# Perceiver layer: cross-attention, selective state-space scan, quantized gated feed-forward

A Trainium2 kernel in raw Bass, and a series of changes to it. Each change is traced through the code, then its result is given.

The kernel takes 128 sequences in 8 blocks of 512 tokens, and each phase overlaps up to three blocks: attention and projections for block `j`, the state-space scan for `j - 1`, and the output projection with the feed-forward for `j - 2`. Phases 0, 1, 8 and 9 are unrolled, and the six between them run in a `Fori` loop of two phases per trip. Every compute engine walks the same `slots` order, with 32 scan chunks per block. For each chunk Pool writes the input product into one of three `state` buffers, VectorE scans it in place, and the tensor engine sums it into `acc`. Hand-placed semaphores order all of this: `reach` waits for a number of posts counted over all blocks so far.

## The inputs

The reference program's inputs, by name, type and shape:

~~~text
x: float32 [128, 32, 256]
ctx_1024: float32 [128, 257, 256]
L0_xattn_Wq: float32 [256, 256]
L0_xattn_bq: float32 [256]
L0_xattn_Wk: float32 [256, 256]
L0_xattn_bk: float32 [256]
L0_xattn_Wv: float32 [256, 256]
L0_xattn_bv: float32 [256]
L0_xattn_Wo: float32 [256, 256]
L0_xattn_bo: float32 [256]
L0_attn_in_w: float32 [512, 256]
L0_attn_in_b: float32 [512]
L0_attn_conv_w: float32 [512, 1, 3]
L0_attn_conv_b: float32 [512]
L0_attn_x_proj_w: float32 [80, 512]
L0_attn_x_proj_b: float32 [80]
L0_attn_dt_w: float32 [512, 64]
L0_attn_dt_b: float32 [512]
L0_attn_A_log: float32 [512, 16]
L0_attn_D_param: float32 [512]
L0_attn_out_w: float32 [256, 512]
L0_attn_out_b: float32 [256]
L0_ffn_w_gate: float32 [1024, 256]
L0_ffn_w_up: float32 [1024, 256]
L0_ffn_w_down: float32 [256, 1024]
~~~

## The kernel

This version passes the check below. Parts that the changes do not touch are left out, as marked.

~~~python
import concourse.bass as bass
from concourse import mybir
from contextlib import ExitStack
SEQS, LEN, DIM, KEYS = 128, 32, 256, 257
INNER, STATES, RANK, HIDDEN = 512, 16, 64, 1024
P = 128
BLOCKS = 8
TOK = SEQS * LEN // BLOCKS
BSEQ = SEQS // BLOCKS
GROUPS = TOK // P
GSEQ = P // LEN
HALVES = DIM // P
TILES = INNER // P
KT = HIDDEN // P
CHUNK = 2
CPT = STATES // CHUNK
SLOTS = TILES * CPT
BG = 4
EPS = 1e-5
MAGIC = 12582912.0
SCALE = DIM ** -0.5
XROWS = RANK + STATES
PAIRED = (1, 4, 7)
DT_BANK = (4, 5, 2, 3)
CAP = 60.0
AGENDA = {
# ... lines 27 to 55 left out
POST_STEPS = {"y_last", "out_proj", "x2", "round_x", "xq_turn", "up", "round_h", "down"}
def perceiver_layer(nc, t, out):
    f32, bf16 = mybir.dt.float32, mybir.dt.bfloat16
    ALU, ACT, AX = mybir.AluOpType, mybir.ActivationFunctionType, mybir.AxisListType
    ctx = ExitStack()
    with ctx:
        def sb(name, shape, dt=f32):
            return ctx.enter_context(nc.sbuf_tensor(name, shape, dt))
        per_block = {}
        def sem(name, per):
            s = ctx.enter_context(nc.semaphore(name))
            per_block[id(s)] = (s, per)
            return s
        def reach(eng, s, block, count):
            value = block * per_block[id(s)][1] + count
            if not isinstance(value, int) or value > 0:
                eng.wait_ge(s, value)
        def after(eng, s, block, g):
            if g or isinstance(block, int):
                reach(eng, s, block, g)
        ident = sb("ident", [P, P])
        ident_b = sb("ident_b", [P, P], bf16)
        own_seq = sb("own_seq", [P, GSEQ])
        qk_w = sb("qk_w", [P, HALVES, DIM])
        vo_w = sb("vo_w", [P, HALVES, DIM])
        o_w = sb("o_w", [P, HALVES, DIM])
# ... lines 82 to 99 left out
        magic = sb("magic", [P, 1])
        pw = sb("pw", [P, GROUPS])
        res = [sb(f"res{i}", [P, GROUPS, DIM]) for i in range(2)]
        u = [sb(f"u{i}", [P, TILES, TOK]) for i in range(2)]
# ... lines 104 to 131 left out
        hq_t = sb("hq_t", [P, KT, P], bf16)
        raw = [sb(f"raw{k}", [P, GROUPS, 6]) for k in range(3)]
        mv = [sb(f"mv{k}", [P, GROUPS, 2]) for k in range(3)]
        ve = [sb(f"ve{k}", [P, GROUPS]) for k in range(3)]
        rstd = [sb(f"rstd{k}", [P, GROUPS]) for k in range(3)]
# ... lines 137 to 146 left out
        au = sb("au", [P, GROUPS])
        hm = sb("hm", [P, GROUPS])
        ht = sb("ht", [P, GROUPS])
        hr = sb("hr", [P, GROUPS])
        sh = sb("sh", [P, GROUPS])
        beta = sb("beta", [P, GROUPS])
        wait_v = sb("wait_v", [P, 1])
        wait_p = sb("wait_p", [P, 1])
        hs = sb("hs", [P, GROUPS])
        hs127 = sb("hs127", [P, GROUPS])
        acc = ctx.enter_context(nc.psum_tensor("acc", [P, 2, TOK], f32))
        bank = ctx.enter_context(nc.psum_tensor("bank", [P, 6, TOK], f32))
        turned = [bank[:, 4 + i, :].bitcast(bf16) for i in range(2)]
        stage = brep[:, :, :].rearrange("p n t -> p (n t)")
# ... lines 161 to 256 left out
        block = ctx.enter_context(nc.Block())
        def slots(pre, scan, post):
            for slot in range(SLOTS):
                if scan:
                    yield "chunk", slot
                for step, g in AGENDA.get(slot, []):
                    in_post = step in POST_STEPS or (step, g) == ("norm", 2)
                    if post if in_post else pre:
                        yield step, g
        def phases(phase, eng):
            phase(0, 0, True, False, False)
            phase(1, 1, True, True, False)
            with eng.Fori(1, BLOCKS // 2) as i:
                phase(2 * i, 0, True, True, True)
                phase(2 * i + 1, 1, True, True, True)
            phase(BLOCKS, 0, False, True, True)
            phase(BLOCKS + 1, 1, False, False, True)
        def last_pre(j):
            return min(j - 1, BLOCKS - 1) if isinstance(j, int) else j - 1
        @block.sync
        def _(sp):
            sp.dma_start(ident[:, :], t["ident"]).then_inc(w_loaded, 16)
            sp.dma_start(own_seq[:, :], t["own_seq"]).then_inc(w_loaded, 16)
            sp.dma_start(wq_s, t["Wq"]).then_inc(w_loaded, 16)
            sp.dma_start(wk_s, t["Wk"]).then_inc(w_loaded, 16)
# ... lines 282 to 297 left out
            sp.dma_start(ffn_f[3], t["w_downT1"]).then_inc(f_loaded, 16)
            def phase(j, par, pre, scan, post):
                if pre:
                    def load_keys_t(g):
                        if g >= 2:
                            reach(sp, scores_done, j, g - 1)
                        else:
                            reach(sp, scores_done, j - 1, g + 3)
                        sp.dma_start(keys_t[g % 2][:, :, :, :], t["keys_t"][j * GROUPS + g])\
                            .then_inc(keys_t_loaded[g % 2], 16)
                    def load_keys_n(g):
                        reach(sp, z_done, j, g)
                        sp.dma_start(keys_n[:, :, :, :], t["keys_n"][j * GROUPS + g]).then_inc(keys_n_loaded, 16)
                        sp.dma_start(keys_l[:, :], t["keys_l"][j * GROUPS + g]).then_inc(keys_n_loaded, 16)
                    load_keys_t(0)
                    load_keys_t(1)
                    load_keys_n(0)
                if post:
                    reach(sp, out_ready, j - 2, GROUPS)
                    sp.dma_start(out[j - 2], res[par][:, :, :]).then_inc(out_stored, 16)
                if pre:
                    reach(sp, out_stored, j - 2, 16)
                    sp.dma_start(res[par][:, :, :], t["x"][j]).then_inc(x_loaded, 16)
                    load_keys_t(2)
                    load_keys_n(1)
                    load_keys_t(3)
                    load_keys_n(2)
                    load_keys_n(3)
                    reach(sp, x_dbl_ready, j, 1)
                    for i in range(BG):
                        reach(sp, b_loaded[i], j - 1, 16)
                    sp.dma_start(t["b_scratch"], x_dbl[RANK:XROWS, :]).then_inc(b_stored, 16)
                    reach(sp, b_stored, j, 16)
                    if isinstance(j, int) and j == 0:
                        sp.wait_ge(w_ready, 1)
                    n = STATES // BG
                    for i in range(BG):
                        reach(sp, input_ready, j - 1, SLOTS - CPT + (i + 1) * n // CHUNK)
                        sp.dma_start(brep[:, i * n:(i + 1) * n, :],
                                     t["b_scratch"][i * n:(i + 1) * n, :].partition_broadcast(P))\
                            .then_inc(b_loaded[i], 16)
            phases(phase, sp)
            sp.wait_ge(out_stored, 16 * BLOCKS)
        @block.gpsimd
        def _(pool):
            nc.gpsimd.memset(ones, 1.0).then_inc(prep_p, 1)
            nc.gpsimd.memset(eps4[:, :], EPS).then_inc(prep_p, 1)
            nc.gpsimd.memset(magic[:, :], MAGIC).then_inc(prep_p, 1)
            nc.gpsimd.memset(pw[:, :], -0.5).then_inc(prep_p, 1)
            for i in range(2):
                nc.gpsimd.memset(h_pad[i][:, :, :], 0.0).then_inc(prep_p, 1)
                nc.gpsimd.memset(decay[i][:, :, :, :], 0.0).then_inc(prep_p, 1)
            pool.wait_ge(prep_p, 8)
            pool.wait_ge(w_ready, 1)
            def phase(j, par, pre, scan, post):
                b, s, f = j, j - 1, j - 2
                def norm(k, block_, src, dst):
                    reach(pool, moments_ready[k], block_, GROUPS)
                    nc.gpsimd.tensor_tensor(ve[k][:, :], mv[k][:, :, 1], eps4[:, :], ALU.add).then_inc(var_ready[k], 1)
                    reach(pool, var_ready[k], block_, 1)
                    nc.gpsimd.tensor_tensor(rstd[k][:, :], ve[k][:, :], pw[:, :], ALU.pow).then_inc(rstd_ready[k], 1)
                    reach(pool, rstd_ready[k], block_, 1)
                    nc.gpsimd.tensor_tensor(wait_p[:, :], pw[:, 0:1], pw[:, 0:1], ALU.add)
                    for g in range(GROUPS):
                        nc.gpsimd.tensor_scalar(dst[:, g, :], src[:, g, :], mv[k][:, g, 0:1], rstd[k][:, g:g + 1],
                                                ALU.subtract, ALU.mult).then_inc(xn_ready[k], 1)
                for step, g in slots(pre, scan, post):
                    if step == "chunk":
                        m, c = divmod(g, CPT)
                        if c == 0:
                            reach(pool, w_done, s, m + 1)
                        if m == 0:
                            reach(pool, b_loaded[c * CHUNK * BG // STATES], s, 16)
                        reach(pool, summed, s, g - 2 if g >= 2 else g - 1)
                        nc.gpsimd.tensor_tensor(
                            state[g % 3][:, :, :],
                            w[:, m, :].unsqueeze(1).to_broadcast((P, CHUNK, TOK)),
                            brep[:, c * CHUNK:(c + 1) * CHUNK, :], ALU.mult).then_inc(input_ready, 1)
                    elif (step, g) == ("norm", 2):
                        norm(2, f, res[par], xn3)
                    elif step == "norm":
                        if g == 0:
                            reach(pool, turned_done[1], b - 1, HALVES)
                        norm(g, b, res[par], xn)
                        reach(pool, xn_ready[g], b, GROUPS)
                        row = vo_row if g == 0 else ob_row
                        nc.gpsimd.tensor_tensor(res[par][:, :, :], res[par][:, :, :],
                                                row[:, :].unsqueeze(1).to_broadcast((P, GROUPS, DIM)),
                                                ALU.add).then_inc(res_biased[g], 1)
                    elif step == "score":
                        reach(pool, probs_ready, b, g + 1)
                        if g >= 1:
                            reach(pool, p_turned, b, g)
                        nc.gpsimd.tensor_tensor(p_last[:, :], own_seq[:, :],
                                                probs[g % 2][:, KEYS - 1:KEYS].to_broadcast((P, GSEQ)),
                                                ALU.mult).then_inc(p_last_ready, 1)
            phases(phase, pool)
        @block.scalar
        def _(act):
            act.wait_ge(w_loaded, 16 * 18)
            nc.scalar.activation(neg_a[:, :, :], neg_a[:, :, :], ACT.Exp).then_inc(prep_a, 1)
# ... lines 399 to 402 left out
            def phase(j, par, pre, scan, post):
                b, s, f = j, j - 1, j - 2
                for step, g in slots(pre, scan, post):
# ... lines 406 to 421 left out
                    elif step == "xq_turn":
                        reach(act, xq_turned, f, 1)
                        nc.scalar.activation(xq_t[:, :, :].rearrange("p h t -> p (h t)"), turned[1],
                                             ACT.Copy).then_inc(xq_t_ready, 1)
                    elif step == "up":
                        reach(act, gate_done, f, g + 1)
                        after(act, h_scaled, f, g)
                        nc.scalar.activation(sg[:, :], bank[:, 0:2, :].rearrange("p a t -> p (a t)"), ACT.Tanh,
                                             scale=ag[:, g:g + 1]).then_inc(gate_tanh, 1)
                    elif step == "round_h":
                        reach(act, hscale_ready, f, g + 1)
                        nc.scalar.activation(hid[:, :], hid[:, :], ACT.Identity, bias=magic[:, 0:1],
                                             scale=sh[:, g:g + 1]).then_inc(h_scaled, 1)
                    elif step == "down":
                        reach(act, hq_turned, f, g + 1)
                        after(act, down_done, f, g)
                        nc.scalar.activation(hq_t[:, :, :].rearrange("p k t -> p (k t)"), turned[0],
                                             ACT.Copy).then_inc(hq_t_ready, 1)
                    elif step == "turn":
                        for h in range(HALVES):
                            reach(act, turned_done[g], b, h + 1)
                            nc.scalar.activation(xn_t[:, h, :], bank[:, h, :], ACT.Copy).then_inc(xn_t_ready[g], 1)
# ... lines 444 to 448 left out
                    elif step == "score":
                        reach(act, scores_done, b, g + 1)
                        reach(act, ebias_ready, b, g + 1)
                        if g >= 2:
                            reach(act, p_turned, b, g - 1)
                            reach(act, p_last_ready, b, g - 1)
                        nc.scalar.activation(probs[g % 2][:, :], bank[:, 2 + g % 2, 0:KEYS], ACT.Exp,
                                             bias=ebias[:, g:g + 1], scale=SCALE,
                                             accum_out=esum[:, g:g + 1]).then_inc(probs_ready, 1)
# ... lines 458 to 483 left out
                    elif step == "silu":
                        for h in range(2):
                            reach(act, conv_done, b, 4 * h + 4)
                            if h:
                                reach(act, u_ready, b, 1)
                            nc.scalar.activation(tanh_u[:, :, :], u[par][:, 2 * h:2 * h + 2, :], ACT.Tanh).then_inc(tanh_done, 1)
                    elif step == "x_proj":
                        reach(act, xp_done, b, 1)
# ... lines 492 to 502 left out
        def _(dve):
            link_count = [0]
            def link(ins):
                link_count[0] += 1
                ins.then_inc(prep_v, 1)
                dve.wait_ge(prep_v, link_count[0])
# ... lines 509 to 520 left out
            link(nc.vector.tensor_reduce(sums[:, 2:3], ffn_f[2], AX.X, ALU.add, apply_absolute_value=True))
            link(nc.vector.tensor_reduce(inv_s[:, 0:1], ffn_f[3], AX.X, ALU.add, apply_absolute_value=True))
            link(nc.vector.tensor_tensor(sums[:, 2:3], sums[:, 2:3], inv_s[:, 0:1], ALU.add))
            dve.wait_ge(prep_mm, 1)
            nc.vector.tensor_copy(qk_w[:, :, :].rearrange("p h d -> p (h d)"), bank[:, 0, :])
# ... lines 526 to 528 left out
            nc.vector.tensor_copy(kb_row[:, :], bank[:, 3, 0:DIM])
            link(nc.vector.tensor_tensor(vo_row[:, :], bank[:, 4, 0:DIM], vo_row[:, :], ALU.add))
            dve.wait_ge(prep_mm, 2)
            link(nc.vector.tensor_scalar(ffn_s[:, :], bank[:, 5, 0:3], 1.0 / (HIDDEN * DIM), 1e-5, ALU.mult, ALU.max))
# ... lines 533 to 537 left out
            for i, q, n in parts:
                link(nc.vector.tensor_scalar(ffn_f[i], ffn_f[i], inv_s[:, n:n + 1], MAGIC, ALU.mult, ALU.add))
                link(nc.vector.tensor_scalar(ffn_f[i], ffn_f[i], MAGIC, 1.0, ALU.subtract, ALU.min))
                link(nc.vector.tensor_scalar(q, ffn_f[i], -1.0, None, ALU.max))
            nc.vector.tensor_scalar(ffn_s[:, :], ffn_s[:, :], 1.0 / 127.0, None, ALU.mult).then_inc(w_ready, 1)
            dve.wait_ge(w_ready, 1)
            dve.wait_ge(prep_a, 2)
            def phase(j, par, pre, scan, post):
                b, s, f = j, j - 1, j - 2
                def stats(k, block_):
                    for i in range(GROUPS):
                        nc.vector.bn_stats(raw[k][:, i, :], res[par][:, i, :]).then_inc(stats_done[k], 1)
                    reach(dve, stats_done[k], block_, GROUPS)
                    nc.vector.memset(wait_v[:, :], 0.0)
                    for i in range(GROUPS):
                        nc.vector.bn_aggr(mv[k][:, i, :], raw[k][:, i, :]).then_inc(moments_ready[k], 1)
                for step, g in slots(pre, scan, post):
                    if step == "chunk":
                        m, c = divmod(g, CPT)
                        reach(dve, decay_ready, s, g + 1)
                        reach(dve, input_ready, s, g + 1)
                        st = state[g % 3][:, :, :]
                        flat = st.rearrange("p c t -> p (c t)")
                        nc.vector.tensor_tensor_scan(flat, decay[g % 2][:, :, :, :].rearrange("p c q l -> p (c q l)"),
                                                     flat, 0.0, ALU.mult, ALU.add).then_inc(scan_done, 1)
                        if c in PAIRED:
                            reach(dve, scan_done, s, g + 1)
                            nc.vector.tensor_tensor(st[:, 0, :], st[:, 0, :], st[:, 1, :], ALU.add).then_inc(paired, 1)
                        if c == 1 and m:
                            done = m - 1
                            reach(dve, summed, s, (done + 1) * CPT)
                            reach(dve, mixed, s - 1, 2)
                            nc.vector.scalar_tensor_tensor(y[:, done, :], u[1 - par][:, done, :],
                                                           cols[:, D_SKIP, done:done + 1], acc[:, done % 2, :],
                                                           ALU.mult, ALU.add).then_inc(y_ready, 1)
                    elif step == "x2":
                        reach(dve, mixed, f, g + 1)
                        r = res[par][:, 2 * g:2 * g + 2, :].rearrange("p g d -> p (g d)")
                        nc.vector.tensor_tensor(r, bank[:, 4 + g, :], r, ALU.add).then_inc(x2_ready, 1)
                    elif (step, g) == ("norm", 2):
                        reach(dve, x2_ready, f, 2)
                        stats(2, f)
                        reach(dve, xn_ready[2], f, GROUPS)
                        nc.vector.tensor_reduce(amx[:, :], xn3[:, :, :], AX.X, ALU.max, apply_absolute_value=True)\
                            .then_inc(xmax_done, 1)
                        reach(dve, xmax_done, f, 1)
                        nc.vector.tensor_scalar(amx[:, :], amx[:, :], 1e-5, None, ALU.max).then_inc(xclip_done, 1)
                        reach(dve, xclip_done, f, 1)
                        nc.vector.reciprocal(iax[:, :], amx[:, :]).then_inc(xinv_done, 1)
                        nc.vector.tensor_scalar(ag[:, :], amx[:, :], ffn_s[:, 0:1], 0.5, ALU.mult, ALU.mult)\
                            .then_inc(alphas_ready, 1)
                        nc.vector.tensor_scalar(au[:, :], amx[:, :], ffn_s[:, 1:2], None, ALU.mult)\
                            .then_inc(alphas_ready, 1)
                        reach(dve, xinv_done, f, 1)
                        nc.vector.tensor_scalar(sx[:, :], iax[:, :], 127.0, None, ALU.mult).then_inc(alphas_ready, 1)
                        reach(dve, alphas_ready, f, 2)
                        nc.vector.tensor_tensor(hs[:, :], ag[:, :], au[:, :], ALU.mult).then_inc(alphas_ready, 1)
# ... lines 595 to 601 left out
                    elif step == "up":
                        reach(dve, gate_tanh, f, g + 1)
                        nc.vector.scalar_tensor_tensor(sg[:, :], sg[:, :], 1.0,
                                                       bank[:, 0:2, :].rearrange("p a t -> p (a t)"),
                                                       ALU.add, ALU.mult).then_inc(gated, 1)
                        reach(dve, gated, f, g + 1)
                        reach(dve, up_done, f, g + 1)
                        after(dve, hq_ready, f, g)
                        nc.vector.tensor_tensor(hid[:, :], sg[:, :], bank[:, 2:4, :].rearrange("p a t -> p (a t)"),
                                                ALU.mult).then_inc(hid_ready, 1)
                        reach(dve, hid_ready, f, g + 1)
                        nc.vector.tensor_reduce(hm[:, g:g + 1], hid[:, :], AX.X, ALU.max, apply_absolute_value=True)\
                            .then_inc(hmax_done, 1)
                        reach(dve, hmax_done, f, g + 1)
# ... lines 616 to 618 left out
                        nc.vector.reciprocal(hr[:, g:g + 1], ht[:, g:g + 1]).then_inc(hinv_done, 1)
                        nc.vector.tensor_scalar(beta[:, g:g + 1], ht[:, g:g + 1], ffn_s[:, 2:3], None, ALU.mult)\
                            .then_inc(beta_ready, 1)
                        reach(dve, hinv_done, f, g + 1)
                        nc.vector.tensor_scalar(sh[:, g:g + 1], hr[:, g:g + 1], hs127[:, g:g + 1], None,
                                                ALU.mult).then_inc(hscale_ready, 1)
                    elif step == "round_h":
                        reach(dve, h_scaled, f, g + 1)
                        after(dve, hq_turned, f, g)
                        nc.vector.tensor_scalar(hq[:, :], hid[:, :], MAGIC, 127.0, ALU.subtract, ALU.min)\
                            .then_inc(hq_ready, 1)
                    elif step == "down":
                        reach(dve, down_done, f, g + 1)
                        reach(dve, beta_ready, f, g + 1)
                        nc.vector.scalar_tensor_tensor(res[par][:, g, :], bank[:, 5, 0:DIM], beta[:, g:g + 1],
                                                       res[par][:, g, :], ALU.mult, ALU.add).then_inc(out_ready, 1)
                    elif step == "y_last":
                        reach(dve, summed, f, SLOTS)
                        nc.vector.scalar_tensor_tensor(y[:, TILES - 1, :], u[par][:, TILES - 1, :],
                                                       cols[:, D_SKIP, TILES - 1:TILES], acc[:, 1, :],
                                                       ALU.mult, ALU.add).then_inc(y_ready, 1)
                    elif step == "norm":
                        if g == 0:
                            reach(dve, x_loaded, b, 16)
                        else:
                            reach(dve, x1_ready, b, 2)
                        stats(g, b)
                        if g == 0:
                            reach(dve, xn_ready[0], b, GROUPS)
                            for i in range(GROUPS):
                                reach(dve, kb_part, b, i)
                                nc.vector.scalar_tensor_tensor(junk[:, :], xn[:, i, :], 1.0, kb_row[:, :],
                                                               ALU.mult, ALU.mult, accum_out=kb[:, i:i + 1])\
                                    .then_inc(kb_part, 1)
                            reach(dve, kb_part, b, GROUPS)
                            nc.vector.tensor_scalar(kb[:, :], kb[:, :], kb_const[:, 0:1], None, ALU.add)\
                                .then_inc(kb_ready, 1)
                            reach(dve, kb_ready, b, 1)
                    elif step == "score":
                        reach(dve, scores_done, b, g + 1)
                        one = slice(g, g + 1)
                        nc.vector.tensor_reduce(mx[:, one], bank[:, 2 + g % 2, 0:KEYS], AX.X, ALU.max)\
                            .then_inc(max_done, 1)
                        reach(dve, max_done, b, g + 1)
                        nc.vector.tensor_scalar(nmx[:, one], mx[:, one], kb[:, one], -SCALE, ALU.add, ALU.mult)\
                            .then_inc(nmax_done, 1)
                        reach(dve, nmax_done, b, g + 1)
                        nc.vector.scalar_tensor_tensor(ebias[:, one], kb[:, one], SCALE, nmx[:, one],
                                                       ALU.mult, ALU.add).then_inc(ebias_ready, 1)
                    elif step == "attend":
                        reach(dve, probs_ready, b, g + 1)
                        nc.vector.reciprocal(rsum[:, g:g + 1], esum[:, g:g + 1]).then_inc(rsum_ready, 1)
                    elif step == "x1":
                        for h in range(2):
# ... lines 673 to 675 left out
                            r = res[par][:, 2 * h:2 * h + 2, :].rearrange("p g d -> p (g d)")
                            nc.vector.tensor_tensor(r, bank[:, 2 + h, :], r, ALU.add).then_inc(x1_ready, 1)
                    elif step == "mix_in":
                        ug = u[par][:, g, :].rearrange("p (q l) -> p q l", l=LEN)
                        reach(dve, h_ready, b, g + 1)
                        for i, (tap, at) in enumerate(((TAP0, 0), (TAP2, 2))):
                            reach(dve, conv_done, b, 2 * g + i)
                            nc.vector.scalar_tensor_tensor(ug, h_pad[g % 2][:, :, at:at + LEN], cols[:, tap, g:g + 1],
                                                           ug, ALU.mult, ALU.add).then_inc(conv_done, 1)
                    elif step == "silu":
                        for h in range(2):
                            reach(dve, tanh_done, b, h + 1)
                            uh = u[par][:, 2 * h:2 * h + 2, :].rearrange("p m t -> p (m t)")
                            nc.vector.scalar_tensor_tensor(uh, tanh_u[:, :, :].rearrange("p m t -> p (m t)"), 1.0, uh,
                                                           ALU.add, ALU.mult).then_inc(u_ready, 1)
                    elif step == "delta":
                        lo, hi = (0, 3) if g == 0 else (3, 4)
                        for m in range(lo, hi):
                            reach(dve, dt_done, b, m + 1)
                            reach(dve, input_ready, s, (m + 1) * CPT)
                            nc.vector.tensor_scalar(w[:, m, :], bank[:, DT_BANK[m], :], cols[:, DT_B, m:m + 1],
                                                    CAP, ALU.add, ALU.min).then_inc(capped, 1)
                        reach(dve, log_ready, b, g + 1)
                        for m in range(lo, hi):
                            reach(dve, decay_ready, s, (m + 1) * CPT)
                            nc.vector.scalar_tensor_tensor(delta[:, m, :], bank[:, DT_BANK[m], :],
                                                           cols[:, DT_B, m:m + 1], w[:, m, :],
                                                           ALU.add, ALU.max).then_inc(delta_ready, 1)
                        for m in range(lo, hi):
                            reach(dve, delta_ready, b, m + 1)
# ... lines 706 to 709 left out
        def _(pe):
            def mm(o, l, r, first=True, last=True):
                return nc.tensor.matmul(o, l, r, start=first, stop=last)
            pe.wait_ge(w_loaded, 16 * 18)
# ... lines 714 to 732 left out
            def phase(j, par, pre, scan, post):
                b, s, f = j, j - 1, j - 2
                before = last_pre(j)
                for step, g in slots(pre, scan, post):
                    if step == "chunk":
# ... lines 738 to 741 left out
                        if pair:
                            reach(pe, paired, s, m * len(PAIRED) + PAIRED.index(c) + 1)
                        else:
                            reach(pe, scan_done, s, g + 1)
                        for i in range(1 if pair else CHUNK):
                            last = mm(acc[:, m % 2, :], ident[:, :], state[g % 3][:, i, :],
                                      c == 0 and i == 0, c == CPT - 1 and (pair or i == CHUNK - 1))
                        last.then_inc(summed, 1)
                    elif step == "out_proj":
                        if g == 0:
                            reach(pe, y_ready, f, TILES)
                            reach(pe, delta_ready, before, TILES)
                            if isinstance(j, int):
                                reach(pe, out_ready, f - 1, GROUPS)
                        for m in range(TILES):
                            last = mm(bank[:, 4 + g // 2, (g % 2) * DIM:(g % 2 + 1) * DIM],
                                      y[:, m, g * P:(g + 1) * P], out_w[:, m, :], m == 0, m == TILES - 1)
                        if g % 2:
                            last.then_inc(mixed, 1)
                    elif step == "xq_turn":
                        reach(pe, xq_ready, f, 1)
# ... lines 763 to 766 left out
                                                           xq[:, i, h * P:(h + 1) * P], ident_b[:, :])
                        last.then_inc(xq_turned, 1)
                    elif step == "up":
                        if g == 0:
                            reach(pe, xq_t_ready, f, 1)
                            reach(pe, delta_ready, before, TILES)
                        after(pe, gated, f, g)
                        for wt, at, signal in ((gate_q, 0, gate_done), (up_q, 2, up_done)):
                            if at:
                                after(pe, hid_ready, f, g)
                            for c in range(2):
                                for h in range(HALVES):
                                    last = mm(bank[:, at + c, :], xq_t[:, h, g * P:(g + 1) * P],
                                              wt[:, h, c * 512:(c + 1) * 512], h == 0, h == HALVES - 1)
                            last.then_inc(signal, 1)
                    elif step == "down":
                        reach(pe, hq_ready, f, g + 1)
                        if g == 0:
                            reach(pe, x2_ready, f, 1)
                        after(pe, hq_t_ready, f, g)
                        for k in range(KT):
                            last = nc.tensor.transpose(turned[0][:, k * P:(k + 1) * P], hq[:, k * P:(k + 1) * P],
                                                       ident_b[:, :])
                        last.then_inc(hq_turned, 1)
                        reach(pe, hq_t_ready, f, g + 1)
                        reach(pe, xq_t_ready, f, 1)
                        after(pe, out_ready, f, g)
                        for k in range(KT):
                            last = mm(bank[:, 5, 0:DIM], hq_t[:, k, :], down_q[:, k, :], k == 0, k == KT - 1)
                        last.then_inc(down_done, 1)
                    elif step == "turn":
                        reach(pe, xn_ready[g], b, GROUPS)
                        if g == 0:
                            reach(pe, gated, f, GROUPS)
                            reach(pe, xn_t_ready[1], b - 1, HALVES)
                        else:
                            reach(pe, z_t_ready, b, HALVES)
                        for h in range(HALVES):
# ... lines 805 to 829 left out
                    elif step == "attend":
# ... lines 831 to 838 left out
                        for k in range(2):
                            nc.tensor.transpose(bank[:, 4, k * P:(k + 1) * P], probs[g % 2][:, k * P:(k + 1) * P],
                                                ident[:, :])
                        mm(bank[0:GSEQ, 4, 2 * P:3 * P], p_last[:, :], ident[:, :]).then_inc(p_turned, 1)
                        reach(pe, p_t_ready, b, g + 1)
                        reach(pe, keys_n_loaded, b, 32 * (g + 1))
# ... lines 845 to 897 left out
            phases(phase, pe)
def _layouts(a):
    import numpy as np
    g = SEQS // GSEQ
    c = a["ctx_1024"].reshape(g, GSEQ, KEYS, DIM)
    def rows(m, parts):
        return m.reshape(parts, P, -1).transpose(1, 0, 2)
    def col(v):
        return v.reshape(TILES, P).T
    conv = a["L0_attn_conv_w"].reshape(INNER, 3)
# ... lines 908 to 932 left out
def kernel(**inputs):
# ... lines 934 to 939 left out
    t = {k: nc.dram_tensor(f"in_{k}", v.shape, mybir.dt.from_np(v.dtype), kind="ExternalInput").ap()
         for k, v in laid.items()}
    t["b_scratch"] = nc.dram_tensor("b_scratch", (STATES, TOK), f32).ap()
    out = nc.dram_tensor("out", (BLOCKS, P, GROUPS, DIM), f32, kind="ExternalOutput").ap()
# ... lines 944 to 947 left out
~~~

## The check

Each version is built for the chip and then run in the instruction-level simulator with its race detector on. The run must end, and the outputs must be finite and agree with the reference within bounds. A version can fail by a data race (a PSUM bank conflict among them), a semaphore race, a deadlock, NaN or inf, wrong values, a read of memory that it has not written, or a refusal by the build. The simulator fills memory that was never written with NaN and refuses most reads of bytes that still belong to an earlier tile.

## Change 1, to the kernel above

~~~diff
--- before.py
+++ after.py
@@ -425,7 +425,7 @@
                                              ACT.Copy).then_inc(xq_t_ready, 1)
                     elif step == "up":
                         reach(act, gate_done, f, g + 1)
-                        after(act, h_scaled, f, g)
+                        reach(act, h_scaled, f, g)
                         nc.scalar.activation(sg[:, :], bank[:, 0:2, :].rearrange("p a t -> p (a t)"), ACT.Tanh,
                                              scale=ag[:, g:g + 1]).then_inc(gate_tanh, 1)
                     elif step == "round_h":
@@ -434,7 +434,7 @@
                                              scale=sh[:, g:g + 1]).then_inc(h_scaled, 1)
                     elif step == "down":
                         reach(act, hq_turned, f, g + 1)
-                        after(act, down_done, f, g)
+                        reach(act, down_done, f, g)
                         nc.scalar.activation(hq_t[:, :, :].rearrange("p k t -> p (k t)"), turned[0],
                                              ACT.Copy).then_inc(hq_t_ready, 1)
                     elif step == "turn":
@@ -606,7 +606,7 @@
                                                        ALU.add, ALU.mult).then_inc(gated, 1)
                         reach(dve, gated, f, g + 1)
                         reach(dve, up_done, f, g + 1)
-                        after(dve, hq_ready, f, g)
+                        reach(dve, hq_ready, f, g)
                         nc.vector.tensor_tensor(hid[:, :], sg[:, :], bank[:, 2:4, :].rearrange("p a t -> p (a t)"),
                                                 ALU.mult).then_inc(hid_ready, 1)
                         reach(dve, hid_ready, f, g + 1)
@@ -624,7 +624,7 @@
                                                 ALU.mult).then_inc(hscale_ready, 1)
                     elif step == "round_h":
                         reach(dve, h_scaled, f, g + 1)
-                        after(dve, hq_turned, f, g)
+                        reach(dve, hq_turned, f, g)
                         nc.vector.tensor_scalar(hq[:, :], hid[:, :], MAGIC, 127.0, ALU.subtract, ALU.min)\
                             .then_inc(hq_ready, 1)
                     elif step == "down":
@@ -634,6 +634,7 @@
                                                        res[par][:, g, :], ALU.mult, ALU.add).then_inc(out_ready, 1)
                     elif step == "y_last":
                         reach(dve, summed, f, SLOTS)
+                        reach(dve, mixed, f - 1, 2)
                         nc.vector.scalar_tensor_tensor(y[:, TILES - 1, :], u[par][:, TILES - 1, :],
                                                        cols[:, D_SKIP, TILES - 1:TILES], acc[:, 1, :],
                                                        ALU.mult, ALU.add).then_inc(y_ready, 1)
@@ -751,8 +752,7 @@
                         if g == 0:
                             reach(pe, y_ready, f, TILES)
                             reach(pe, delta_ready, before, TILES)
-                            if isinstance(j, int):
-                                reach(pe, out_ready, f - 1, GROUPS)
+                            reach(pe, out_ready, f - 1, GROUPS)
                         for m in range(TILES):
                             last = mm(bank[:, 4 + g // 2, (g % 2) * DIM:(g % 2 + 1) * DIM],
                                       y[:, m, g * P:(g + 1) * P], out_w[:, m, :], m == 0, m == TILES - 1)
@@ -770,10 +770,10 @@
                         if g == 0:
                             reach(pe, xq_t_ready, f, 1)
                             reach(pe, delta_ready, before, TILES)
-                        after(pe, gated, f, g)
+                        reach(pe, gated, f, g)
                         for wt, at, signal in ((gate_q, 0, gate_done), (up_q, 2, up_done)):
                             if at:
-                                after(pe, hid_ready, f, g)
+                                reach(pe, hid_ready, f, g)
                             for c in range(2):
                                 for h in range(HALVES):
                                     last = mm(bank[:, at + c, :], xq_t[:, h, g * P:(g + 1) * P],
@@ -783,14 +783,14 @@
                         reach(pe, hq_ready, f, g + 1)
                         if g == 0:
                             reach(pe, x2_ready, f, 1)
-                        after(pe, hq_t_ready, f, g)
+                        reach(pe, hq_t_ready, f, g)
                         for k in range(KT):
                             last = nc.tensor.transpose(turned[0][:, k * P:(k + 1) * P], hq[:, k * P:(k + 1) * P],
                                                        ident_b[:, :])
                         last.then_inc(hq_turned, 1)
                         reach(pe, hq_t_ready, f, g + 1)
                         reach(pe, xq_t_ready, f, 1)
-                        after(pe, out_ready, f, g)
+                        reach(pe, out_ready, f, g)
                         for k in range(KT):
                             last = mm(bank[:, 5, 0:DIM], hq_t[:, k, :], down_q[:, k, :], k == 0, k == KT - 1)
                         last.then_inc(down_done, 1)
~~~

The change turns every printed `after` call into `reach`, adds a `mixed` wait before the `y_last` write of `y`, and makes the `out_ready` wait in `out_proj` unconditional. Two things are to be checked: whether every wait newly issued at `g` of 0 inside `Fori` names a count its producer reaches without needing the waiter, and whether `mixed` reaches the count for `f - 1` independently of `y_last`.

Outside `Fori`, `after` and `reach` issue the same waits. Inside it, at `g` of 0, each swapped wait asks for 4f posts, the last four of them from block `f - 1`, one phase back. `h_scaled` and `hq_ready` are posted by the waiting engine itself. `hq_turned` and `down_done` come from the tensor engine's `down` of that block. The tensor engine already took `hq_t_ready` at 4f in its last `down`, and `gated` at 4f in `turn`. `hid_ready` leads through `hscale_ready` and `h_scaled` to the `hq_ready` that `down` took. `out_ready`, 4(f - 1) + 4, is posted by VectorE's `down`, which waits for `down_done` and `beta_ready` of its own block. No producer needs its waiter, and in the first phase of the loop `f` is 0 and the counts are 0.

`out_proj` posts `mixed` at `g` of 1 and 3, two per block, so the new wait asks for 2(f - 1) + 2 = 2f. VectorE's `x2` at `g` of 1 took that same count for block `f - 1` one phase earlier. The count therefore stands before `y_last` of block `f` is issued.

Verdict: it passes the check.

Result: the version passed the check.

## Change 2, to the kernel above

~~~diff
--- before.py
+++ after.py
@@ -751,8 +751,7 @@
                         if g == 0:
                             reach(pe, y_ready, f, TILES)
                             reach(pe, delta_ready, before, TILES)
-                            if isinstance(j, int):
-                                reach(pe, out_ready, f - 1, GROUPS)
+                            reach(pe, out_ready, f - 1, GROUPS)
                         for m in range(TILES):
                             last = mm(bank[:, 4 + g // 2, (g % 2) * DIM:(g % 2 + 1) * DIM],
                                       y[:, m, g * P:(g + 1) * P], out_w[:, m, :], m == 0, m == TILES - 1)
@@ -770,10 +769,10 @@
                         if g == 0:
                             reach(pe, xq_t_ready, f, 1)
                             reach(pe, delta_ready, before, TILES)
-                        after(pe, gated, f, g)
+                        reach(pe, gated, f, g)
                         for wt, at, signal in ((gate_q, 0, gate_done), (up_q, 2, up_done)):
                             if at:
-                                after(pe, hid_ready, f, g)
+                                reach(pe, hid_ready, f, g)
                             for c in range(2):
                                 for h in range(HALVES):
                                     last = mm(bank[:, at + c, :], xq_t[:, h, g * P:(g + 1) * P],
~~~

The change makes the tensor engine's `out_ready` wait in `out_proj` unconditional and replaces `after` by `reach` for its `gated` and `hid_ready` waits in `up`. Two things are to be checked: whether the `out_ready` count for `f - 1` is reached inside `Fori` without depending on the waiting `out_proj`, and whether the `gated` and `hid_ready` counts at `g` of 0 are reached before any work that `up` itself must release.

`out_ready` is posted by VectorE's `down`, four times per block. The wait before `out_proj` asks for 4(f - 1) + 4 = 4f, the last four being the posts of block `f - 1`, made in the previous phase. That `down` waits for `down_done`, from matmuls the tensor engine issued one phase earlier, and for `beta_ready`, which VectorE posts itself. Neither needs `out_proj` of block `f`. In the first phase of the loop `f` is 0 and the count is 0.

At `g` of 0, `gated` and `hid_ready` are each asked for 4f as well. `turn` in the previous phase already held the tensor engine at `reach(pe, gated, f, GROUPS)`, where that phase's `f` is one lower: the same 4f. For `hid_ready`, the last `down` of block `f - 1` took `hq_ready` at 4f. VectorE posts that after `h_scaled`, which follows `hscale_ready`, which VectorE posts only after its own `reach(dve, hid_ready, f, g + 1)`. Both counts stand before `up` of block `f` begins, and for `g` of 1 to 3 `after` and `reach` issue the same wait.

Verdict: it passes the check.

Result: the version passed the check.

## Change 3, to the kernel above

~~~diff
--- before.py
+++ after.py
@@ -368,7 +368,7 @@
                             reach(pool, w_done, s, m + 1)
                         if m == 0:
                             reach(pool, b_loaded[c * CHUNK * BG // STATES], s, 16)
-                        reach(pool, summed, s, g - 2 if g >= 2 else g - 1)
+                        reach(pool, summed, s, g - 2)
                         nc.gpsimd.tensor_tensor(
                             state[g % 3][:, :, :],
                             w[:, m, :].unsqueeze(1).to_broadcast((P, CHUNK, TOK)),
@@ -388,8 +388,7 @@
                         reach(pool, probs_ready, b, g + 1)
                         if g >= 1:
                             reach(pool, p_turned, b, g)
-                        nc.gpsimd.tensor_tensor(p_last[:, :], own_seq[:, :],
-                                                probs[g % 2][:, KEYS - 1:KEYS].to_broadcast((P, GSEQ)),
+                        nc.gpsimd.tensor_scalar(p_last[:, :], own_seq[:, :], probs[g % 2][:, KEYS - 1:KEYS], None,
                                                 ALU.mult).then_inc(p_last_ready, 1)
             phases(phase, pool)
         @block.scalar
~~~

The change makes the Pool engine's `summed` wait use `g - 2` for every chunk and computes `p_last` by `tensor_scalar` with a `probs` column as scalar operand. Two things are to be checked: whether the `summed` count at chunks 0 and 1 covers the previous block's last read of the `state` buffer being written, and whether the scalar operand gives `p_last` the same product as the broadcast.

Each chunk's last matmul posts `summed` once, 32 per block, and the buffer is `state[g % 3]`. Chunk 0 takes `state[0]`, last used by chunk 30; chunk 1 takes `state[1]`, last used by chunk 31. The waits are now 32s - 2 and 32s - 1, which the matmuls of chunks 29 and 30 post, so each stops one chunk short. Chunk 0 also takes the new block's first `w_done` and `b_loaded[0]`. Chunk 1 takes no `w_done` wait and repeats the `b_loaded[0]` count, so only `summed` is new to it.

In the first phase of the loop `s` is 1. One phase earlier Pool posts `input_ready` 32 with the product of chunk 31, which releases VectorE's scan of `state[1]`, and Pool goes on to the next phase. Chunk 30's matmul brings `summed` to 31. Chunk 1 passes, and Pool writes `state[1]` with nothing ordering that write after the scan of chunk 31.

The scalar operand is sound: one `probs` value per partition times the 4 columns of `own_seq` is the product the broadcast gave, behind the same `probs_ready` wait.

Verdict: it fails with a data race.

Result: the version failed with a data race.

~~~text
RaceCondition: Single-core race (core 0)
WRITE(state1) without proper synchronization with prior op WRITE(state1) which is DVE instruction #203, but this WRITE is only synchronized with DVE instructions through #200.
Prior Instruction I-2674 : DVE TensorScalarPtr wait:S[input_ready]>=32 out=[dt.float32@state1_set:[[1024, 128], [1, 1024]]] in=[dt.float32@decay1_set:[[1024, 128], [1, 1024]], 0, dt.float32@state1_set:[[1024, 128], [1, 1024]]] op0=AluOpType.mult reverse0=False op1=AluOpType.add reverse1=False apply_transpose=False is_tensor_scalar_addr=False is_scalar_tensor_tensor=True is_tensor_tensor_scan=True negate_second_output=False  update:S[scan_done]++1
[cut]
~~~
